# A change to a kernel

A Trainium2 kernel in raw Bass. Each change is traced through the code before it is run; then its result is given, and at the end why.

## The inputs

From the reference program:

~~~python
kernel_name = 'mk_gnn_preln_d1_gnn_r8_98e71b'
_drawn_inputs = setup_inputs
def setup_inputs(seed: int=0):
    np.random.seed(seed)
    _w = jnp.asarray
    def _rec_inputs():
        import jax
        import jax.numpy as jnp
        _gk = jax.random.key(seed)
        x = -0.0005121 + 1.001 * jax.random.normal(jax.random.fold_in(_gk, 1), (12500, 64), jnp.float32)
        _s = jax.random.randint(jax.random.fold_in(_gk, 2), (100000,), 0, 12500, jnp.int32)
        _d = jax.random.randint(jax.random.fold_in(_gk, 3), (100000,), 0, 12500, jnp.int32)
        _loop = jnp.arange(12500, dtype=jnp.int32)
        src = jnp.concatenate([_s, _d, _loop])
        dst = jnp.concatenate([_d, _s, _loop])
        _o = jnp.argsort(dst, stable=True)
        src = src[_o]
        dst = dst[_o]
        edge_weight1 = jax.random.uniform(jax.random.fold_in(_gk, 12), (212500, 1), jnp.float32, 0.0, 0.999999)
        return (x, src, dst, edge_weight1)
    x, src, dst, edge_weight1 = _rec_inputs()
    def _L0_gnn_setup():
        import jax, jax.numpy as jnp
        import numpy as np
        N_NODES = 6250
        N_EDGES = 100000
        NODE_NF = 64
        HIDDEN_NF = 128
        def _linear_params(key, fan_in, fan_out):
            kw, kb = jax.random.split(key)
            bound = 1.0 / np.sqrt(fan_in)
            W = jax.random.uniform(kw, (fan_in, fan_out), minval=-bound, maxval=bound, dtype=jnp.float32)
            b = jax.random.uniform(kb, (fan_out,), minval=-bound, maxval=bound, dtype=jnp.float32)
            return (W, b)
        key = jax.random.key(seed)
        ks = jax.random.split(key, 8)
        h = jax.random.normal(ks[0], (N_NODES, NODE_NF), dtype=jnp.float32)
        row = jax.random.randint(ks[1], (N_EDGES,), 0, N_NODES)
        col = jax.random.randint(ks[2], (N_EDGES,), 0, N_NODES)
        dist = jax.random.uniform(ks[3], (N_EDGES, 1), dtype=jnp.float32)
        eW1, eb1 = _linear_params(ks[4], 2 * NODE_NF + 1, HIDDEN_NF)
        eW2, eb2 = _linear_params(ks[5], HIDDEN_NF, HIDDEN_NF)
        nW1, nb1 = _linear_params(ks[6], HIDDEN_NF + NODE_NF, HIDDEN_NF)
        nW2, nb2 = _linear_params(ks[7], HIDDEN_NF, NODE_NF)
        return {'h': h, 'row': row, 'col': col, 'dist': dist, 'eW1': eW1, 'eb1': eb1, 'eW2': eW2, 'eb2': eb2, 'nW1': nW1, 'nb1': nb1, 'nW2': nW2, 'nb2': nb2}
    _L0_gnn_all = _L0_gnn_setup()
    _L0_gnn_in = {k: v for k, v in _L0_gnn_all.items() if k in ('eW1', 'eb1', 'eW2', 'eb2', 'nW1', 'nb1', 'nW2', 'nb2')}
    del _L0_gnn_all
    return {'x': x, 'src': src, 'dst': dst, 'edge_weight1': edge_weight1, 'L0_gnn_eW1': _L0_gnn_in['eW1'], 'L0_gnn_eb1': _L0_gnn_in['eb1'], 'L0_gnn_eW2': _L0_gnn_in['eW2'], 'L0_gnn_eb2': _L0_gnn_in['eb2'], 'L0_gnn_nW1': _L0_gnn_in['nW1'], 'L0_gnn_nb1': _L0_gnn_in['nb1'], 'L0_gnn_nW2': _L0_gnn_in['nW2'], 'L0_gnn_nb2': _L0_gnn_in['nb2']}
def setup_inputs(seed=0):
    import zlib
    import numpy as np
    out = dict(_drawn_inputs(seed))
    spreads = {}
    factors = {'edge_weight1': 43.543, 'L0_gnn_eb1': 2.706, 'L0_gnn_nb1': 4.602}
    for name, (base, spread) in spreads.items():
        noise = np.random.default_rng([zlib.crc32(name.encode()), seed]).standard_normal(out[name].shape)
        drawn = base * np.exp(spread * noise) if base else spread * noise
        out[name] = jnp.asarray(drawn.astype(out[name].dtype))
    for name, factor in factors.items():
        out[name] = (out[name] * factor).astype(out[name].dtype)
    return out
~~~

## The kernel

This version passes the check below. Parts that the changes do not touch are left out, as marked.

~~~python
import concourse.bass as bass
from concourse import mybir
from contextlib import ExitStack
N, NF, HF = 12500, 64, 128
E = 212500
P = 128
NB = (N + P - 1) // P
NPAD = NB * P
LAST = N - (NB - 1) * P
NBIN = NB + 1
C = 1664
LASTC = E - (P - 1) * C
GC = 4
SC = 32
NS = C // SC
LR = 3
R = 1 << LR
CHB = ((SC * P + NBIN * (R - 1)) // R + NBIN + P - 1) // P
CH = CHB * P
CW = CHB * R
U = 4
NG = 440
NT = NG * U
TRASH = NT * P // R
SIDE0 = TRASH + NS * CH
CPT = P // R
assert E // R + NB * CPT <= NT * CPT
NFC = N // 512
LASTF = (N - NFC * 512) // 4
# ... lines 30 to 35 stand in the diff
PW = NPL * CW
NBT = POSB
NJ = 7
MARK = 0x4000
LOW = 0x1FFF
ROWS = [2 * (j % NJ) + j // NJ for j in range(NBT)]
CB2 = 16
def ge(eng, sem, val):
    if not isinstance(val, int) or val > 0:
        eng.wait_ge(sem, val)
def gnn(nc, x, src, dst, ew, eW1, eb1, eW2, eb2, nW1, nb1, nW2, nb2, out):
    fp32, bf16, i32, fp16 = mybir.dt.float32, mybir.dt.bfloat16, mybir.dt.int32, mybir.dt.float16
    ALU, ACT, AX = mybir.AluOpType, mybir.ActivationFunctionType, mybir.AxisListType
    ds = bass.ds
    rec_d = nc.dram_tensor("rec_d", (SIDE0 + 4 * P, R * 4), fp32).ap()
    rows_d = rec_d[0:TRASH, :].rearrange("c (r w) -> (c r) w", w=4)
    q_d = nc.dram_tensor("q_d", (NPAD, HF), fp32).ap()
    hT_d = nc.dram_tensor("hT_d", (NF, NPAD + P), fp32).ap()
    u_d = nc.dram_tensor("u_d", (HF, NPAD), fp32).ap()
    with ExitStack() as ctx:
        def sb(name, shape, dt):
            return ctx.enter_context(nc.sbuf_tensor(name, shape, dt))
        def sem(name):
            return ctx.enter_context(nc.semaphore(name))
# ... lines 60 to 68 left out
        LATE = sb("LATE", [P, NT], i32)
        BT = LATE[0:1, :]
        LD = LATE[:, 0:ND * P // 2].bitcast(bf16).rearrange("p (k a) -> p k a", a=P)
        BK = LATE[:, ND * P // 2:(ND * P + C) // 2].bitcast(bf16)
        IO4 = LATE[:, (ND * P + C) // 2:(ND * P + C) // 2 + 2 * NBIN].bitcast(bf16).rearrange("p (b r) -> p b r", r=4)
# ... lines 74 to 77 left out
        W1ab = sb("W1ab", [NF, 2, HF], fp32)
        c_bc = sb("c_bc", [P, HF], fp32)
        b2_bc = sb("b2_bc", [P, HF], fp32)
        msk = sb("msk", [P, 3], fp32)
        epsc = sb("epsc", [P, 1], fp32)
        B2 = sb("B2", [P, U, HF], bf16)
        W2 = sb("W2", [HF, HF], fp32)
        eb1c = sb("eb1c", [HF, 1], fp32)
        nb1c = sb("nb1c", [HF, 1], fp32)
        nW1a = sb("nW1a", [NF, HF], fp32)
        nW1b = sb("nW1b", [HF, HF], fp32)
        nW2s = sb("nW2s", [HF, NF], fp32)
        nb2_bc = sb("nb2_bc", [P, NF], fp32)
        P3all = sb("P3", [P, 3 * NPAD], bf16)
        P3 = [P3all[:, q * NPAD:(q + 1) * NPAD] for q in range(3)]
        XA = P3all[:, 0:2 * NFC * 4 * NF].bitcast(fp32).rearrange("p (c f) -> p c f", f=4 * NF)
        UA = P3all[:, 2 * NFC * 4 * NF:2 * NFC * 4 * NF + 2 * NPAD].bitcast(fp32)
        BIG = sb("BIG", [P, NPAD], fp32)
# ... lines 96 to 110 left out
        OREC = NPAD - 16 * CW
# ... lines 112 to 117 left out
        BKN, LO = (P3all[:, a * C:(a + 1) * C] for a in (2, 3))
# ... lines 119 to 124 left out
        def scratch(rows, cols):
            nonlocal o1
            o1 += 2 * cols
            assert o1 <= 3 * NPAD
            return P3all[0:rows, o1 - 2 * cols:o1].bitcast(fp32)
# ... lines 130 to 146 left out
        OB = [t[:, HD * QC:].rearrange("p (l c) -> p l c", c=QC) for t in PLN]
        assert o1 + 2 * (HD + 16) * QC <= 3 * NPAD
        AHEAD = 4
        VO = 2 * NPAD + AHEAD * HF
        CV = (3 * NPAD - VO) // (2 * NPL * SC) * SC
        VALP = [t.bitcast(fp16).rearrange("p (c v k) -> p c v k", v=NPL, k=2)
                for t in (P3all[:, VO:VO + 2 * NPL * CV], VTAIL)]
        assert o1 <= VO and HF % (16 * NPL) == 0
        GA = sb("GA", [P, 4 * U * HF], fp32)
        used = [0]
        def ga(shape, dt):
            o, used[0] = used[0], used[0] + shape[1]
            assert used[0] <= 4 * U * HF
# ... lines 160 to 179 left out
        MSK = ga([P, NJ], i32)
        BITS = ga([P, CB2], i32)
        SELR = ga([P, GC * P], fp32).bitcast(bf16).rearrange("p (h k a) -> p h k a", h=2, a=P)
        CB = 7
        NCH = NB // CB
        XC = [sb(f"XC{j}", [P, CB, NF], fp32) for j in range(2)]
        XM = sb("XM", [P, CB, NF], fp32)
        SQ = sb("SQ", [P, CB, NF], fp32)
        H = [sb(f"H{j}", [P, CB, NF], fp32) for j in range(2)]
        st = sb("st", [P, 4, CB], fp32)
        b2s = XM[:, 0:3, :].rearrange("p a f -> p (a f)").bitcast(bf16).rearrange("p (q f) -> p q f", f=HF)
        b2r = SQ[:, 0:2, :].rearrange("p a f -> p (a f)")
        HT = [sb(f"HT{j}", [NF, CB * P], fp32) for j in range(2)]
        QSall = sb("QS", [P, 2 * CB * HF], fp32)
        QS = [QSall[:, j * CB * HF:(j + 1) * CB * HF].rearrange("p (b f) -> p b f", f=HF) for j in range(2)]
        T32 = QSall[:, 0:C].bitcast(i32)
        BG = 4
        RW = [sb(f"RW{k}", [P, BG * U, 4], fp32) for k in range(2)]
# ... lines 198 to 203 stand in the diff
        OHT = [OHS[:, 2048 + k * 512:2048 + (k + 1) * 512] for k in range(2)]
        ED = sb("ED", [P, 8 * 512], fp32)
        OHf = [ED[:, k * 512:(k + 1) * 512].rearrange("p (u a) -> p u a", a=P) for k in range(4)]
        E1 = [ED[:, (4 + k) * 512:(5 + k) * 512] for k in range(2)]
        E2 = [ED[:, (6 + k) * 512:(7 + k) * 512] for k in range(2)]
        F1 = E1 + E2
        IOJ = ED[:, 0:CH // 2].bitcast(fp16)
        IR = (NT + 15) // 16
        INI = ED[:, 3072:3072 + IR * 4]
        DCI = ED[:, CH:CH + CHB]
        IOT = ED[:, 3584:3584 + NG]
        o1 = CH + CHB
        def ed(cols):
            nonlocal o1
            o1 += cols
            assert o1 <= 3584
            return ED[:, o1 - cols:o1]
        SIDE = [ed(R * 4) for k in range(4)]
        XI, SJ, S1, AIX = ed(NS + 1), ed(NS), ed(NS), ed(NS).bitcast(i32)
        ee3 = ed(NS * 3 // 2).bitcast(bf16).rearrange("p (s k) -> p s k", k=3)
        lT = ed(NS)
        MM = ed(CH // 2 + 1).bitcast(bf16)
        MT = ed(256).bitcast(bf16)
        T16 = [ed(SC * CB2 // 2) for k in range(2)]
        T16b = [t.bitcast(bf16).rearrange("p (c j) -> p c j", j=CB2) for t in T16]
        T16i = [t.bitcast(i32).rearrange("p (c j) -> p c j", j=CB2 // 2) for t in T16]
        BTt = [ed(2 * P).bitcast(bf16) for k in range(2)]
        assert o1 <= 3072
        SELC = ED[:, CH // 2:CH // 2 + 4 * CW].bitcast(bf16).rearrange("p (c b) -> p c b", b=CW)
        assert CH // 2 + 4 * CW <= CH
        banks = [ctx.enter_context(nc.psum_tensor(f"bk{i}", [P, 512], fp32)) for i in range(8)]
        TRb = banks[4][:, 256:512].bitcast(bf16)
        PZ = [banks[2 + k][:, 0:PW] for k in range(2)]
        DZ = [banks[2 + k][:, PW:PW + 3 * CHB] for k in range(2)]
        XTb = banks[6][:, 256:512].bitcast(bf16)
        TPb = [banks[k][:, :].bitcast(bf16)[:, 0:512] for k in range(2)]
        HU = HT[0][:, 0:P]
# ... lines 241 to 252 stand in the diff
        assert NFC % QC3 == 0
        s_fx = [sem(f"s_fx{k}") for k in range(NQ)]
        s_fy = [sem(f"s_fy{k}") for k in range(NQ)]
        s_v = sem("s_v")
        NW = 12
        def blocks(g, engine):
# ... lines 259 to 264 stand in the diff
        OFF = 2 * NU + 6
        NSLOT = NR + NU
        def step(t):
            a = t - t % 2 * (NU + 1)
            i = a // (2 * NU) * 2 + t % 2
            return (i, a % (2 * NU) // 2) if a >= 0 and i < NS // 2 else None
        when = {x: n for n, x in enumerate(x for x in map(step, range(NSLOT)) if x)}
        def batch(b):
            return b // 8, b % 8 * 2
        LEAD = 2
        def ended(t):
            p = step(t) if t >= 0 else None
            return p[0] if p and p[1] == NU - 1 else None
        def bits_at(t):
            if ended(t) is not None:
                return 2 * ended(t)
            if ended(t - 5) is not None:
                return 2 * ended(t - 5) + 1
            return None
        def flip_at(t):
            for d in (2, 3):
                if t % 2 == OFF % 2 and bits_at(t - d) is not None:
                    return bits_at(t - d)
            return None
        def node_steps(parts):
            at = {}
            for q in range(NCH):
                t0 = 24 + 30 * q
                for name, off, f in parts:
                    if off is None:
# ... lines 295 to 300 left out
        def stage_out(e, q):
            e.wait_ge(s["ht"], 2 * (q + 1))
            e.dma_start(hT_d[:, q * CB * P:(q + 1) * CB * P], HT[q % 2][:, :]).then_inc(s_hq[q % 2], 16)
            if q == NCH - 1:
                e.dma_start(hT_d[:, NPAD:NPAD + P], HT[q % 2][:, 0:P]).then_inc(s_hq[q % 2], 16)
            e.wait_ge(s["qc"], CB * (q + 1))
            e.dma_start(q_d[q * CB * P:(q + 1) * CB * P, :].rearrange("(b p) f -> p b f", p=P),
                        QS[q % 2][:, :, :]).then_inc(s_hq[q % 2], 16)
# ... lines 309 to 317 left out
        def _(e):
            e.wait_ge(s["ms"], 3)
            for t, a, sm in ((SRC, src, s["es"]), (DST, dst, s["ed"])):
                for r0, r1 in ((0, 112), (112, P - 1)):
                    e.dma_start(t[r0:r1, :], a[r0 * C:r1 * C].rearrange("(p c) -> p c", c=C)).then_inc(sm, 16)
                e.dma_start(t[P - 1:P, 0:LASTC], a[full:E].rearrange("(p c) -> p c", c=LASTC)).then_inc(sm, 16)
            e.wait_ge(s["ini"], 1)
# ... lines 325 to 327 left out
            for t, a in ((W1ab[:, 0, :], eW1[0:NF, :]), (W1ab[:, 1, :], eW1[NF:2 * NF, :]),
                         (c_bc[:, :], eW1[2 * NF:2 * NF + 1, :].broadcast_to([P, HF])),
                         (b2_bc[:, :], eb2.rearrange("(a n) -> a n", a=1).broadcast_to([P, HF])),
                         (W2[:, :], eW2), (eb1c[:, :], eb1.rearrange("(n a) -> n a", a=1)),
                         (nb1c[:, :], nb1.rearrange("(n a) -> n a", a=1)),
                         (nW1a[:, :], nW1[0:NF, :]), (nW1b[:, :], nW1[NF:NF + HF, :]), (nW2s[:, :], nW2),
                         (nb2_bc[:, :], nb2.rearrange("(a n) -> a n", a=1).broadcast_to([P, NF]))):
                e.dma_start(t, a).then_inc(s["w"], 16)
            def load_x(t, c0, nb, sm):
                rows = x[c0 * P:min(N, (c0 + nb) * P), :]
                k = rows.shape[0] // P
                e.dma_start(t[:, 0:k, :], rows[0:k * P, :].rearrange("(b p) f -> p b f", p=P)).then_inc(sm, 16)
                if k < nb:
                    e.dma_start(t[0:LAST, k, :], rows[k * P:, :]).then_inc(sm, 16)
            def load_next(q):
                ge(e, s["xm"], q - 1)
                if q == NCH - 1:
# ... lines 345 to 351 left out
            load_next(0)
            for t in range(32, OFF + 8 * (NS + 2)):
                q = (t - 32) // 30
                if (t - 32) % 30 == 0 and q <= NCH:
                    if q + 1 < NCH:
                        load_next(q + 1)
                    if q:
                        stage_out(e, q - 1)
                q = (t - OFF - 23) // 8
                if (t - OFF - 23) % 8 == 0 and 0 <= q < NS:
                    side(q)
            for k in range(4):
                e.wait_ge(s[f"scat{k}"], 16 * CHB * (NS // 4))
            e.wait_ge(s["acc"], 16 * (NS + 1))
            rg = rows_d.rearrange("(g u p) w -> p g u w", p=P, u=BG * U)
            def load_rec(i, k):
                ge(e, s["ix"], i * 2 + (k - 1))
                e.dma_start(RW[k][:, :, :], rg[:, ds(i * 2 + k, 1), :, :].rearrange("p a u w -> p (a u) w"))\
# ... lines 370 to 378 stand in the diff
                a, b = q * QC3 * 512, min(NPAD, (q + 1) * QC3 * 512)
                e.dma_start(UA[:, a:b], u_d[:, a:b]).then_inc(s_fx[q], 16)
            def load_nodes(q):
                if q < NQ - 1:
                    e.dma_start(XA[:, q * QC3:(q + 1) * QC3, :],
                                x[q * QC3 * 512:(q + 1) * QC3 * 512, :].rearrange("(c p j) f -> p c (j f)", p=P, j=4))\
                     .then_inc(s_fy[q], 16)
                else:
                    e.dma_start(XL[0:LASTF, :], x[NFC * 512:N, :].rearrange("(p j) f -> p (j f)", j=4))\
                     .then_inc(s_fy[q], 16)
            load_u(0)
            for q in range(NQ):
                if q + 1 < NQ:
                    load_u(q + 1)
                load_nodes(q)
            for q in range(NQ):
                store(e, q)
            e.wait_ge(s["outs"], 16 * NQ)
        @block.gpsimd
        def _(e):
# ... lines 399 to 408 left out
            e.memset(epsc[:, :], EPS).then_inc(s["ep"], 1)
# ... lines 410 to 414 left out
            for t, pat, b0, cm in ((SI[:, :], [[CH, NS]], TRASH, 0), (DCI, [[P, CHB]], 0, 1),
                                   (SJ, [[0, NS // 4], [P, 4]], SIDE0, 1), (IOT, [[1, NG]], 0, 0), (IOJ, [[1, CH]], 0, 0), (IO4[:, :, :], [[1, NBIN], [0, 4]], 0, 0)):
# ... lines 417 to 442 left out
            def join(q):
                e.wait_ge(s[f"sd{q % 4}"], 16 * (q // 4 + 1))
                e.wait_ge(s["acc"], 16 * (q + 1))
                e.indirect_dma_start(rec_d, bass.IndirectOffsetOnAxis(ap=AIX[0:NB, q:q + 1], axis=0),
                                     SIDE[q % 4][0:NB, :], None, compute_op=ALU.add).then_inc(s["acc"], 16)
            for v in range(8 * (NS + 2) + 4):
                if v == 0:
                    clear()
                if v % 8 == 3 and v >= 27:
                    join(v // 8 - 3)
                for q, c in ((v // 8 - 1, v % 8 - 4), (v // 8 - 2, v % 8 + 4)):
                    if 0 <= q < NS and 0 <= c < CHB:
                        scatter(q, c)
            e.wait_ge(s_hq[0], 32 * (NCH // 2))
            e.wait_ge(s_hq[1], 32 * (NCH // 2) + 16)
            def gather(g):
                k = g % 4
                for u in range(U):
                    if u == 0:
# ... lines 462 to 467 stand in the diff
            e.wait_ge(s["ix"], 1)
            for g in range(NG):
                gather(g)
        @block.vector
        def _(e):
            own = [0]
            def link(ins):
                own[0] += 1
                ins.then_inc(s_v, 1)
                e.wait_ge(s_v, own[0])
            def mark(ins):
                own[0] += 1
                ins.then_inc(s_v, 1)
                return own[0]
            e.wait_ge(s["io"], 6)
            iw = INI.rearrange("p (r w) -> p r w", w=4)[:, :, 1:2].bitcast(i32)
            e.tensor_scalar(iw, iw, 13, MARK << 16, ALU.logical_shift_left, ALU.bitwise_or).then_inc(s["ini"], 1)
            link(e.tensor_scalar(identf[:, :], iof[:, :], pidx[:, :], None, ALU.is_equal))
            link(e.tensor_scalar(cl[:, 0:1], pidx[:, :], -4.0, None, ALU.add))
# ... lines 487 to 490 left out
            link(e.tensor_scalar(li, li, 19, MARK << 16, ALU.logical_shift_left, ALU.bitwise_or))
            e.tensor_copy(iob[:, :], Lf)
            e.tensor_scalar(identb[:, :], iof[:, :], pidx[:, :], None, ALU.is_equal)
            e.tensor_scalar(negb[:, :], iof[:, :], pidx[:, :], -1.0, ALU.is_equal, ALU.mult)
            e.tensor_scalar(Um[:, :], iof[:, :], pidx[:, :], None, ALU.is_le)
            e.tensor_scalar(NMI[:, :], iof[:, :], pidx[:, :], -float(2 << 22), ALU.is_equal, ALU.mult)
            link(e.tensor_scalar(Ls[:, :], iof[:, :], pidx[:, :], None, ALU.is_gt))
            for k in range(ND):
                ins = e.scalar_tensor_tensor(out=LD[:, k, :], in0=identf[:, :], scalar=float(1 << (POSB + k)),
                                             in1=Ls[:, :], op0=ALU.mult, op1=ALU.add)
            ins.then_inc(s["cm"], 1)
            e.wait_ge(s["es"], 48)
            for q in range(NQC):
# ... lines 504 to 506 left out
                link(e.tensor_single_scalar(T32[:, cs], T32[:, cs], 15, op=ALU.bitwise_and))
# ... lines 508 to 512 left out
                for b in range(16):
                    ins = e.tensor_scalar(OB[q % 2][:, b, :], LO[:, cs], float(b), None, ALU.is_equal)
                ins.then_inc(s["o1"], 1)
            link(e.tensor_scalar(cl[:, 7:8], pidx[:, :], -16.0, None, ALU.mult))
            link(e.tensor_scalar(BOFF, iof[0:HD, :], cl[0:HD, 7:8], None, ALU.add))
# ... lines 518 to 520 left out
            e.sem_inc(s["sp"], 1)
            e.tensor_scalar(Lf[:, :], iof[:, :], pidx[:, :], None, ALU.is_gt)
            link(e.tensor_scalar(cl[:, 0:1], pidx[:, :], 1.0, None, ALU.add))
# ... lines 524 to 545 left out
            e.tensor_single_scalar(CODE[:, 2:3], CODE[:, 0:1], R - 1, op=ALU.bitwise_and)
# ... lines 547 to 549 left out
            for j, k in ((0, 1), (1, 4)):
                link(e.tensor_tensor(X32[:, CB2 * j:CB2 * (j + 1)], CODE[:, k:k + 1].broadcast_to([P, CB2]), BITS[:, :],
                                     ALU.bitwise_and))
# ... lines 553 to 555 left out
            link(e.tensor_reduce(PC, XF.rearrange("p (t j) -> p t j", j=CB2), axis=AX.X, op=ALU.add))
            link(e.tensor_scalar(XF, XF, 2.0, -1.0, ALU.mult, ALU.add))
            link(e.tensor_tensor(XW, XF.rearrange("p (t j) -> p t j", j=CB2), PWR.rearrange("p (t j) -> p t j", j=CB2), ALU.mult))
            link(e.tensor_scalar(XW[:, :, 2 * NJ:2 * NJ + 1], PC.rearrange("p (t j) -> p t j", j=1), -1.0, 1.0, ALU.mult, ALU.add))
# ... lines 560 to 563 left out
            link(e.tensor_tensor(ccT[:, :], CN2[:, :, 0], CN2[:, :, 1], ALU.add))
            link(e.tensor_tensor_scan(gA[0][:, :], onesf[:, 0:NS], ccT[:, :], 0.0, ALU.mult, ALU.add))
# ... lines 566 to 569 left out
            link(e.scalar_tensor_tensor(out=ccT[:, :], in0=XI[:, 1:NS + 1], scalar=1.0, in1=XI[:, 0:NS],
                                        op0=ALU.add, op1=ALU.subtract))
            e.sem_inc(s["cc"], 1)
            link(e.scalar_tensor_tensor(out=lT, in0=XI[:, 0:NS], scalar=-float(R), in1=gA[1][:, :],
                                        op0=ALU.mult, op1=ALU.add))
# ... lines 575 to 577 left out
            link(e.scalar_tensor_tensor(out=lb2[:, :, 0], in0=lbT[:, :], scalar=float(R), in1=lT,
                                        op0=ALU.mult, op1=ALU.add))
            link(e.tensor_tensor(lb2[:, :, 1], lb2[:, :, 0], CN2[:, :, 0], ALU.add))
# ... lines 581 to 583 left out
            def values(n):
                if n == 0:
                    link(e.tensor_scalar(SRC, SRC, MARK >> 6, (MARK >> 6) + P - 1, ALU.bitwise_or, ALU.bitwise_and))
                elif n == 1:
                    e.wait_ge(s["edc"], 48)
                    link(e.tensor_single_scalar(T32, TWI, 26, op=ALU.logical_shift_right))
# ... lines 590 to 593 left out
                elif n == 3:
                    e.wait_ge(s["ed"], 48)
                    e.tensor_single_scalar(DST, DST, MARK, op=ALU.bitwise_or).then_inc(s["vp"], 1)
                elif n == 4:
                    e.tensor_scalar(T32, TWI, LOW, MARK, ALU.bitwise_and, ALU.bitwise_or).then_inc(s["vp"], 1)
                elif n == 5:
                    link(e.tensor_scalar(TWI, TWI, 13, LOW, ALU.logical_shift_right, ALU.bitwise_and))
                else:
                    e.tensor_single_scalar(TWI, TWI, MARK, op=ALU.bitwise_or).then_inc(s["vp"], 1)
            def block_tiles():
                link(e.tensor_scalar(cli[:, :], XI[:, NS:NS + 1], float(CPT), None, ALU.add))
                link(e.tensor_single_scalar(cli[:, :], cli[:, :], 7 - LR, op=ALU.arith_shift_right))
                link(e.tensor_scalar(cl[:, 4:5], cli[:, :], cl[:, 1:2], None, ALU.mult))
                e.sem_inc(s["tl"], 1)
            def addresses():
                e.wait_ge(s["tb"], 1)
                link(e.tensor_copy(cl[:, 5:6], banks[4][:, 0:1]))
                link(e.tensor_tensor(cl[:, 6:7], cl[:, 5:6], cl[:, 4:5], ALU.add))
                link(e.tensor_scalar(cl[:, 5:6], cl[:, 5:6], float(CPT), None, ALU.mult))
                link(e.tensor_scalar(dd[:, :], XI[:, 0:NS], cl[:, 5:6], None, ALU.add))
                e.tensor_copy(AIX, dd[:, :]).then_inc(s["ai"], 1)
                link(e.tensor_tensor(dd[:, :], dd[:, :], lbT[:, :], ALU.subtract))
                link(e.tensor_scalar(dd[:, :], dd[:, :], cl[:, 1:2], None, ALU.mult))
                link(e.scalar_tensor_tensor(out=dl[:, :], in0=SI[:, :], scalar=cl[:, 2:3], in1=dd[:, :],
                                            op0=ALU.mult, op1=ALU.add))
                e.sem_inc(s["df"], 1)
                link(e.tensor_tensor(S1, SJ, lbT[:, :], ALU.subtract))
                link(e.tensor_scalar(S1, S1, cl[:, 1:2], None, ALU.mult))
                link(e.scalar_tensor_tensor(out=S1, in0=SI[:, :], scalar=cl[:, 2:3], in1=S1,
                                            op0=ALU.mult, op1=ALU.add))
# ... lines 624 to 637 left out
            def bits(c):
                i, h = c // 2, c % 2
                if h == 0:
                    e.wait_ge(s["tt"], when[i, NU - 1] + 1)
                    link(e.tensor_copy(PI[:, :], POS[i % 2][:, :]))
                    link(e.tensor_scalar(PA[:, :], PI[:, :], (1 << NJ) - 1, 8, ALU.bitwise_and, ALU.logical_shift_left))
# ... lines 644 to 646 left out
                e.tensor_tensor(T16i[c % 2][:, :, 0:NJ],
                                PX[:, h * SC:(h + 1) * SC].rearrange("p (c j) -> p c j", j=1).broadcast_to([P, SC, NJ]),
                                MSK[:, :].rearrange("p (c j) -> p c j", c=1).broadcast_to([P, SC, NJ]), ALU.bitwise_and)\
# ... lines 650 to 652 left out
            def colval(m):
# ... lines 654 to 657 left out
                e.tensor_tensor(BV[m % 3].rearrange("p c (v b k) -> p c v b k", v=NPL, k=2),
# ... lines 659 to 661 left out
                                .broadcast_to([P, 8, NPL, CW // 2, 2]), ALU.mult).then_inc(s["bv"], 1)
# ... lines 663 to 666 left out
            def records(q):
# ... lines 668 to 673 left out
                e.tensor_reduce(dsum[:, :], DZ[q % 2].rearrange("p (m k) -> p m k", k=3), axis=AX.X, op=ALU.add)\
                 .then_inc(s["up"], 1)
            def indexed(q):
                e.wait_ge(s["up"], q + 1)
                e.scalar_tensor_tensor(out=IDX[q % 4][:, :], in0=dsum[:, :], scalar=1.0, in1=DCI,
                                       op0=ALU.mult, op1=ALU.add).then_inc(s["dr"], 1)
            def tile_blocks(k, half):
                if half == 0:
                    if k:
                        link(e.tensor_scalar(cl[:, 6:7], cl[:, 6:7], -float(NG), None, ALU.add))
                    e.tensor_scalar(MT[0:NB, 0:NG], IOT[0:NB, :],
                                    cl[0:NB, 6:7], None, ALU.is_ge).then_inc(s["m"], 1)
                else:
                    e.wait_ge(s["mb"], k + 1)
                    link(e.tensor_scalar(BT[0:1, k * NG:(k + 1) * NG], banks[0][0:1, 0:NG],
                                         float(NB - 1), float(HF), ALU.min, ALU.mult))
# ... lines 690 to 692 left out
            def norm1(q, _):
                X = XC[q % 2]
                nx = sum(16 * (1 + (r == NCH - 1)) for r in range(q % 2, q + 1, 2))
                e.wait_ge(s_x[q % 2], nx)
                link(e.tensor_reduce(st[:, 0, :], X[:, :, :], axis=AX.X, op=ALU.add))
                link(e.tensor_scalar(st[:, 1, :], st[:, 0, :], 1.0 / NF, None, ALU.mult))
                ge(e, s["h"], CB * q)
                link(e.tensor_tensor(XM[:, :, :], X[:, :, :], bc(st[:, 1, :]), ALU.subtract))
                e.sem_inc(s["xm"], 1)
                if q == NCH - 3:
                    e.memset(X[:, CB - 1, :], 0.0).then_inc(s["ms"], 1)
            def norm2(q, _):
                e.wait_ge(s["rt"], q + 1)
                link(e.reciprocal(st[:, 3, :], st[:, 3, :]))
                e.sem_inc(s["rcp"], 1)
            node = node_steps(((0, 0, norm1), (0, 3, norm2)))
            e.wait_ge(s["zero"], 16 * 16)
            for t in range(NR + OFF + 4):
# ... lines 711 to 723 left out
                if bits_at(t) is not None:
# ... lines 725 to 745 left out
            for q in range(3):
                link(e.tensor_scalar(b2s[:, q, :], b2s[:, q, :], msk[:, q:q + 1], None, ALU.mult))
            link(e.tensor_tensor(b2s[:, 0, :], b2s[:, 0, :], b2s[:, 1, :], ALU.add))
            link(e.tensor_tensor(b2s[:, 0, :], b2s[:, 0, :], b2s[:, 2, :], ALU.add))
            link(e.tensor_copy(B2[:, :, :], b2s[:, 0:1, :].broadcast_to([P, U, HF])))
# ... lines 751 to 753 left out
            e.memset(AGG[:, OREC:NPAD], 0.0).then_inc(s["ad"], 1)
            def decode(j, k, n, used=None):
                raw = RW[k].bitcast(i32)
                e.wait_ge(s_rec[k], n * 16 + 16)
                if used is not None:
                    e.wait_ge(s["oh"], used)
                    e.wait_ge(s["st"], used)
                e.tensor_scalar(LOWS[k][:, :], raw[:, :, 2], 13, LOW, ALU.logical_shift_right, ALU.bitwise_and)\
                 .then_inc(s["dk"], 1)
                e.tensor_scalar(LI[k][:, :], raw[:, :, 0], 19, 19, ALU.logical_shift_right, ALU.logical_shift_left)
                e.wait_ge(s["dk"], j * 2 + 1)
                e.scalar_tensor_tensor(out=LOWS[k][:, :], in0=raw[:, :, 3], scalar=LOW << 13, in1=LOWS[k][:, :],
                                       op0=ALU.bitwise_and, op1=ALU.bitwise_or).then_inc(s["dk"], 1)
                e.tensor_scalar(IX[k][:, :], raw[:, :, 1], 13, MARK - 1, ALU.logical_shift_right, ALU.bitwise_and)
                e.wait_ge(s["dk"], j * 2 + 2)
                e.scalar_tensor_tensor(out=EW[k][:, :], in0=raw[:, :, 0], scalar=13, in1=LOWS[k][:, :],
                                       op0=ALU.logical_shift_left, op1=ALU.bitwise_or).then_inc(s["ix"], 1)
            def build(g, k, j=None):
                if j is not None:
                    e.wait_ge(s["ix"], j + 1)
                ge(e, s["tp"], g - 3)
                ge(e, s["of"], g - 3)
                li = LI[k // BG][:, :].bitcast(fp32)
                for u in range(U):
# ... lines 778 to 790 stand in the diff
                vs = blocks(g, mybir.EngineType.DVE)
                for u, v in enumerate(vs):
# ... lines 793 to 820 stand in the diff
                return (XA[:, c, :], P) if c < NFC else (XL[0:LASTF, :], LASTF)
            def bias(q):
                e.wait_ge(s_fy[q], 16)
                if q < NQ - 1:
                    t, rows, k = XA[:, q * QC3:(q + 1) * QC3, :].rearrange("p c (j f) -> p (c j) f", f=NF), P, 4 * QC3
                else:
                    t, rows, k = XL[0:LASTF, :].rearrange("p (j f) -> p j f", f=NF), LASTF, 4
                e.tensor_tensor(t, t, nb2_bc[0:rows, :].rearrange("p (a f) -> p a f", a=1).broadcast_to([rows, k, NF]),
                                ALU.add).then_inc(s["fb"], 1)
            def hidden(c):
                w = 512 if c < NFC else 4 * LASTF
                e.wait_ge(s["fz"], c + 1)
                e.wait_ge(s_fx[c // QC3], 16)
                u = UA[:, c * 512:c * 512 + w]
                e.tensor_tensor(u, banks[c % 4][:, 0:w], u, ALU.add).then_inc(s["fa"], 1)
            def finish(c):
                t, rows = chunk(c)
                e.wait_ge(s["fu"], c + 1)
                e.wait_ge(s["fb"], c // QC3 + 1)
                e.tensor_tensor(t, banks[4 + c % 3][0:rows, 0:4 * NF], t, ALU.add).then_inc(s["fo"], 1)
# ... lines 841 to 848 left out
        def _(e):
# ... lines 850 to 887 left out
            e.wait_ge(s["sp"], 1)
# ... lines 889 to 957 left out
            def flip(q, hb):
                if hb == 0:
                    e.wait_ge(s["w"], 16 * 11)
                    e.wait_ge(s["h"], CB * (q + 1))
                    ge(e, s["p3"], CB * q)
                    ge(e, s["qc"], CB * q)
                else:
                    e.wait_ge(s["ht"], 2 * q + 1)
# ... lines 966 to 968 left out
                last.then_inc(s["t1"] if hb else s["hd"], 1)
            def pq(q, b):
                B = q * CB + b
                e.wait_ge(s["ht"], 2 * (q + 1))
                ge(e, s["p3"], B - 1)
                ge(e, s["qc"], B - 1)
                e.matmul(banks[5 + B % 2][:, 0:2 * HF], HT[q % 2][:, b * P:(b + 1) * P],
                         W1ab[:, :, :].rearrange("p a b -> p (a b)"), start=True, stop=True).then_inc(s["pq"], 1)
            def less1(q, b):
                B = q * CB + b
                e.wait_ge(s["qc"], B + 1)
                e.matmul(banks[5 + B % 2][:, 0:HF], negb[:, :], P3[0][:, HF * B:HF * (B + 1)], start=False, stop=True,
                         skip_group_check=True).then_inc(s["r1"], 1)
            def less2(q, b):
                B = q * CB + b
                e.wait_ge(s["p2c"], B + 1)
                e.matmul(banks[5 + B % 2][:, 0:HF], negb[:, :], P3[1][:, HF * B:HF * (B + 1)], start=False, stop=True,
                         skip_group_check=True).then_inc(s["r2"], 1)
            node = node_steps(((0, 6, lambda q, _: flip(q, 0)), (0, 9, lambda q, _: flip(q, 1)), (0, None, pq), (2, None, less1), (4, None, less2)))
            for t in range(NR + OFF + 4):
# ... lines 989 to 1001 left out
                if flip_at(t) is not None:
# ... lines 1003 to 1016 left out
                if NSLOT < t <= NSLOT + 12 and (t - NSLOT - 1) % 3 == 0:
                    k = (t - NSLOT - 1) // 3
                    e.wait_ge(s["m"], k + 1)
                    e.matmul(banks[0][0:1, 0:NG], ones[0:NB, 0:1],
                             MT[0:NB, 0:NG],
# ... lines 1022 to 1024 left out
            def mA(g, k):
# ... lines 1026 to 1028 left out
                for u in range(U):
                    last = e.transpose(tp[:, u * P:(u + 1) * P], OHb[k][:, u, :], identb[:, :])
                last.then_inc(s["tp"], 1)
            def mB(g, k):
                vs = blocks(g, mybir.EngineType.PE)
                e.wait_ge(s["oT"], g + 1)
                e.wait_ge(s["st"], g + 1)
                ge(e, s["e1"], g - 1)
                for u, v in enumerate(vs):
                    z = banks[2 + k % 2][:, u * P:(u + 1) * P]
                    e.matmul(z, G[k * U + u], identf[:, :], is_transpose=True, start=True, stop=False)
                    for q in range(3):
                        last = e.matmul(z, P3[q][:, ds(v, HF)], OHT[k % 2][:, u * P:(u + 1) * P],
                                        start=False, stop=(q == 2))
                last.then_inc(s["z1"], 1)
            def mC(g, k):
# ... lines 1045 to 1048 left out
                for u in range(U):
                    last = e.matmul(z[:, u * HF:(u + 1) * HF], E1[k % 2][:, u * P:(u + 1) * P], W2[:, :],
                                    start=False, stop=(u == U - 1))
                last.then_inc(s["z2"], 1)
            def mD(g, k):
                e.wait_ge(s["e2"], g + 1)
                e.wait_ge(s["of"], g + 1)
                ge(e, s["ad"], (g - 1) * U + 1)
                for u in range(U):
                    last = e.matmul(banks[6 + k % 2][:, u * P:(u + 1) * P], E2[k % 2][:, u * HF:(u + 1) * HF],
                                    OHf[k][:, u, :], start=True, stop=True)
                last.then_inc(s["ap"], 1)
            e.wait_ge(s["p3"], NB)
            e.wait_ge(s["qc"], NB)
# ... lines 1063 to 1078 left out
            for lo, hi in ((1, NB), (NB, NG // 4)):
                with e.Fori(lo, hi) as i:
# ... lines 1081 to 1090 left out
            for g in range(4 * (NG // 4), NG):
# ... lines 1092 to 1095 left out
            mD(NG - 2, (NG - 2) % 4)
            mC(NG - 1, (NG - 1) % 4)
            mD(NG - 1, (NG - 1) % 4)
# ... lines 1099 to 1104 left out
            def outer(c):
                w, rows = (512, P) if c < NFC else (4 * LASTF, LASTF)
# ... lines 1107 to 1109 left out
                for j in range(4):
                    last = e.matmul(banks[4 + c % 3][0:rows, j * NF:(j + 1) * NF], hid[:, j, :],
# ... lines 1112 to 1119 left out
        def _(e):
            e.wait_ge(s["ms"], 3)
            e.wait_ge(s["es"], 48)
            ewf = ew.rearrange("n a -> (n a)")
            for r0, r1 in ((0, 112), (112, P - 1)):
                e.dma_start(TWv[r0:r1, :], ewf[r0 * C:r1 * C].rearrange("(p c) -> p c", c=C)).then_inc(s["edc"], 16)
# ... lines 1126 to 1162 left out
            def root(q, _):
                e.wait_ge(s["xm"], q + 1)
                ge(e, s["rcp"], q)
                for b in range(CB):
                    e.activation(SQ[:, b, :], XM[:, b, :], ACT.Square, accum_out=st[:, 2, b:b + 1]).then_inc(s["var"], 1)
                e.wait_ge(s["var"], CB * (q + 1))
                e.activation(st[:, 3, :], st[:, 2, :], ACT.Sqrt, scale=1.0 / NF, bias=epsc[:, :]).then_inc(s["rt"], 1)
            def scaled(q, _):
                e.wait_ge(s["rcp"], q + 1)
                ge(e, s["t1"], q - 1)
                for b in range(CB):
                    e.activation(H[q % 2][:, b, :], XM[:, b, :], ACT.Relu, scale=st[:, 3, b:b + 1]).then_inc(s["h"], 1)
            def tohT(q, hb):
                if hb == 0 and q >= 2:
                    e.wait_ge(s_hq[q % 2], 32 * (q // 2))
                e.wait_ge(s["t1"] if hb else s["hd"], q + 1)
# ... lines 1179 to 1181 left out
                e.activation(HT[q % 2][:, hb * 512:hb * 512 + n], banks[5][0:NF, 0:n], ACT.Copy).then_inc(s["ht"], 1)
            def split1(q, b):
                B = q * CB + b
                o = HF * B
                e.wait_ge(s["pq"], B + 1)
                z = banks[5 + B % 2]
                e.activation(P3[0][:, o:o + HF], z[:, 0:HF], ACT.Copy)
                e.activation(QS[q % 2][:, b, :], z[:, HF:2 * HF], ACT.Copy).then_inc(s["qc"], 1)
            def split2(q, b):
                B = q * CB + b
                o = HF * B
                e.wait_ge(s["r1"], B + 1)
                e.activation(P3[1][:, o:o + HF], banks[5 + B % 2][:, 0:HF], ACT.Copy).then_inc(s["p2c"], 1)
            def split3(q, b):
                B = q * CB + b
                o = HF * B
                e.wait_ge(s["r2"], B + 1)
                ge(e, s["bv"], min(4 * NS, (B + 1 - AHEAD) * HF // (16 * NPL)))
                e.activation(P3[2][:, o:o + HF], banks[5 + B % 2][:, 0:HF], ACT.Copy).then_inc(s["p3"], 1)
# ... lines 1201 to 1209 left out
            e.wait_ge(s["ep"], 1)
            for t in range(NR + OFF + 4):
# ... lines 1212 to 1214 left out
                if flip_at(t) is not None:
# ... lines 1216 to 1224 left out
            def tcopy(g, k):
                e.wait_ge(s["tp"], g + 1)
                ge(e, s["z1"], g - 1)
                e.activation(OHT[k % 2], TPb[k % 2], ACT.Copy).then_inc(s["oT"], 1)
                ge(e, s["ap"], g - 3)
                e.activation(OHf[k], OHb[k], ACT.Copy).then_inc(s["of"], 1)
            def silu1(g, k):
                e.wait_ge(s["z1"], g + 1)
# ... lines 1233 to 1238 left out
            def load_h(i):
                e.dma_start(HU, hT_d[:, ds(i * P, P)]).then_inc(s["hl"], 16)
            def node_part(i):
# ... lines 1242 to 1245 left out
                e.dma_start(u_d[:, ds(i * P, P)], US).then_inc(s["us"], 16)
                load_h(i + 1)
            e.wait_ge(s["w"], 16 * 11)
            e.wait_ge(s_hq[0], 32 * (NCH // 2))
            e.wait_ge(s_hq[1], 32 * (NCH // 2) + 16)
# ... lines 1251 to 1258 left out
            for lo, hi in ((1, NB), (NB, NG // 4)):
                with e.Fori(lo, hi) as i:
# ... lines 1261 to 1267 left out
            for g in range(4 * (NG // 4), NG):
# ... lines 1269 to 1271 left out
            silu2(NG - 1, (NG - 1) % 4)
# ... lines 1273 to 1295 left out
~~~

## The check

Each version is built for the chip and then run in the instruction-level simulator with its race detector on. The run must end, and the outputs must be finite and agree with the reference within bounds. A version can fail by a data race, a semaphore race, a deadlock, NaN or inf, wrong values, a read of memory that it has not written, or a refusal by the build. The simulator fills memory that was never written with NaN and refuses most reads of bytes that still belong to an earlier tile.

## Change 1, to the kernel above

~~~diff
--- before.py
+++ after.py
@@ -30,6 +30,9 @@
 assert NFC * 512 + 4 * LASTF == N and NG % 8 == 0
 EPS = 1e-5
 POSB = 13
+SG = 16
+SFIRST, SLOT = 16 + 11, 15
+NSPEC = (NG - 8 - SG) // SG
 ND = 24 - POSB
 HC = SC // 2
 NPL = 4
@@ -198,6 +201,9 @@
         LI = [sb(f"LI{k}", [P, BG * U], i32) for k in range(2)]
         EW = [sb(f"EW{k}", [P, BG * U], i32) for k in range(2)]
         IX = [sb(f"IX{k}", [P, BG * U], i32) for k in range(2)]
+        GS = [sb(f"GS{k}", [P, HF], fp32) for k in range(2)]
+        RAWS = LATE[32:32 + NSPEC, 0:4 * P]
+        ROWI = LATE[32:32 + NSPEC, 4 * P:5 * P]
         LOWS = [sb(f"LOWS{k}", [P, BG * U], i32) for k in range(2)]
         G = [GA[:, k * HF:(k + 1) * HF] for k in range(4 * U)]
         OHb = [OHS[:, k * 512:(k + 1) * 512].rearrange("p (u a) -> p u a", a=P) for k in range(4)]
@@ -241,12 +247,13 @@
         US = QS[0][:, 0, :]
         XL = GA[:, 0:4 * NF]
         names = ("hl um uc us fa es sp bt pk oq sm cs rr hc fb cst io w ms ed edc o1 f1 cc lb tl tb df dq m mb o2 p2 tt lbb bi cm vw cb tr tc dc da co vp xs x8 xt sl bv a1 so mm dd dr up rec ai sd0 sd1 sd2 sd3 acc ix "
-                 "xm sq h t1 ht pq p1 r1 r2 p2c p3 rcp ep dk qc fin htd qd ini scat0 scat1 scat2 scat3 "
+                 "xm sq h t1 ht pq p1 r1 r2 p2c p3 rcp ep dk rs ri qc fin htd qd ini scat0 scat1 scat2 scat3 "
                  "oh st ad tp z1 z2 ap oT of e1 e2 zero var rt hd fz fu fo fd outs one").split()
         s = {n: sem("s_" + n) for n in names}
         s_x = [sem(f"s_x{j}") for j in range(2)]
         s_hq = [sem(f"s_hq{j}") for j in range(2)]
         s_rec = [sem(f"s_rec{k}") for k in range(2)]
+        s_row = [sem(f"s_row{k}") for k in range(4)]
         s_g = [sem(f"s_g{k}") for k in range(4 * U)]
         QC3 = 3
         NQ = NFC // QC3 + 1
@@ -259,6 +266,10 @@
             return nc.values_load_multi_w_load_instructions(
                 BT[0:1, ds(g * U, U)], engines=[engine], min_val=0, max_val=(NB - 1) * P,
                 skip_runtime_bounds_check_because="BT is clipped to them when it is made")[1]
+        def special(g, slot):
+            return slot == SLOT and g >= SFIRST and (g - SFIRST) % SG == 0 and (g - SFIRST) // SG < NSPEC
+        def landed(g, slot):
+            return 16 * sum(not special(h, slot) for h in range(slot // U, g + 1, 4))
         block = ctx.enter_context(nc.Block())
         NU = 2 * SC // GC
         NR = NS // 2 * NU
@@ -370,9 +381,30 @@
                  .then_inc(s_rec[k], 16)
             for k in range(2):
                 load_rec(0, k)
-            with e.Fori(1, NG // (2 * BG)) as i:
-                for k in range(2):
-                    load_rec(i, k)
+            r0 = (SFIRST % SG * U + SLOT % U) * P
+            e.dma_start(RAWS, rows_d[0:(NSPEC + 1) * SG * U * P, :].rearrange("(s r) w -> s r w", r=SG * U * P)
+                        [1:NSPEC + 1, r0:r0 + P, :].rearrange("s r w -> s (r w)")).then_inc(s["rs"], 16)
+            def rows(sp, a, b):
+                if a == 0:
+                    ge(e, s["st"], SFIRST + (sp - 2) * SG + 1 if sp >= 2 else 0)
+                for r in range(a, b, 4):
+                    vs = nc.values_load_multi_w_load_instructions(
+                        ROWI[sp:sp + 1, r:r + 4], engines=[mybir.EngineType.SP], min_val=0, max_val=NPAD - 1,
+                        skip_runtime_bounds_check_because="destinations are rows of q_d")[1]
+                    for j, v in enumerate(vs):
+                        e.dma_start(GS[sp % 2][r + j:r + j + 1, :], q_d[ds(v, 1), :]).then_inc(s_row[j], 16)
+            e.wait_ge(s["ri"], 1)
+            e.wait_ge(s_hq[0], 32 * (NCH // 2))
+            e.wait_ge(s_hq[1], 32 * (NCH // 2) + 16)
+            nb = 2
+            for sp in range(NSPEC):
+                for part_ in range(SG // BG):
+                    rows(sp, part_ * P * BG // SG, (part_ + 1) * P * BG // SG)
+                    load_rec(nb // 2, nb % 2)
+                    nb += 1
+            while nb < NG // BG:
+                load_rec(nb // 2, nb % 2)
+                nb += 1
             e.wait_ge(s["z1"], NG)
             e.wait_ge(s["us"], 16 * NB)
             def load_u(q):
@@ -462,6 +494,8 @@
                         ge(e, s["z1"], g - 3)
                     if u == 2 and g + 1 < NG and (g + 1) % BG == 0:
                         e.wait_ge(s["ix"], (g + 1) // BG + 1)
+                    if special(g, k * U + u):
+                        continue
                     e.indirect_dma_start(G[k % 4 * U + u], None, q_d,
                                          bass.IndirectOffsetOnAxis(ap=IX[g // BG % 2][:, k * U + u:k * U + u + 1], axis=0))\
                      .then_inc(s_g[k % 4 * U + u], 16)
@@ -778,13 +812,23 @@
                     w = k % BG * U + u
                     ins = e.tensor_scalar(OHb[k % 4][:, u, :], iob[:, :], li[:, w:w + 1], None, ALU.is_equal)
                 ins.then_inc(s["oh"], 1)
-            def weigh(i, k):
-                ew = EW[k // BG][:, :].bitcast(fp32)
+            def weigh(n, i=None):
+                ew = EW[n // BG % 2][:, :].bitcast(fp32)
                 for u in range(U):
-                    w = k % BG * U + u
-                    e.wait_ge(s_g[k % 4 * U + u], i * 32 + (k // 4 * 16 + 16))
-                    ins = e.scalar_tensor_tensor(out=G[k % 4 * U + u], in0=c_bc[:, :], scalar=ew[:, w:w + 1],
-                                                 in1=G[k % 4 * U + u], op0=ALU.mult, op1=ALU.add)
+                    w = n % BG * U + u
+                    slot = n % 4 * U + u
+                    own = G[slot]
+                    if special(n, slot):
+                        sp = (n - SFIRST) // SG
+                        own = GS[sp % 2]
+                        for q in range(4):
+                            e.wait_ge(s_row[q], (sp + 1) * 4 * P if i is None else i * (8 * P) + (sp + 1) * 4 * P)
+                        e.wait_ge(s["z1"], n - 3 if i is None else i * BODY + (n - 3))
+                    else:
+                        e.wait_ge(s_g[slot], landed(n, slot) if i is None
+                                  else i * (landed(n + BODY, slot) - landed(n, slot)) + landed(n, slot))
+                    ins = e.scalar_tensor_tensor(out=G[slot], in0=c_bc[:, :], scalar=ew[:, w:w + 1], in1=own,
+                                                 op0=ALU.mult, op1=ALU.add)
                 ins.then_inc(s["st"], 1)
             def add(g, k):
                 e.wait_ge(s["ap"], g + 1)
@@ -793,28 +837,31 @@
                     e.wait_ge(s["ad"], g * U + (u + 1))
                     e.tensor_tensor(AGG[:, ds(v, P)], banks[6 + k % 2][:, u * P:(u + 1) * P],
                                     AGG[:, ds(v, P)], ALU.add).then_inc(s["ad"], 1)
+            def run(n, i=None):
+                g, b = (n, 0) if i is None else (i * BODY + n, i * (BODY // BG))
+                m = n + 1
+                if m < NG:
+                    build(g + 1, m % 8, b + m // BG if m % BG == 0 else None)
+                weigh(n, i)
+                if n >= 2:
+                    add(g - 2, (n - 2) % 4)
+                if m % BG == 0 and n + 5 < NG:
+                    decode(b + m // BG + 1, (m // BG + 1) % 2, (m // BG + 1) // 2 if i is None else i * (BODY // 8) + (m // BG + 1) // 2,
+                           g + 1)
+            BODY = 2 * SG
             decode(0, 0, 0)
             decode(1, 1, 0)
             build(0, 0, 0)
-            for k in range(8):
-                build(k + 1, (k + 1) % 8, (k + 1) // BG if (k + 1) % BG == 0 else None)
-                weigh(0, k)
-                if k >= 2:
-                    add(k - 2, k % 4)
-                if k % BG == BG - 1:
-                    decode(2 + k // BG, k // BG, 1, k + 1)
-            with e.Fori(1, NG // 8 - 1) as i:
-                for k in range(8):
-                    build(i * 8 + (k + 1), (k + 1) % 8, i * 2 + (k + 1) // BG if (k + 1) % BG == 0 else None)
-                    weigh(i, k)
-                    add(i * 8 + (k - 2), k % 4)
-                    if k % BG == BG - 1:
-                        decode(i * 2 + (2 + k // BG), k // BG, i + 1, i * 8 + (k + 1))
-            for g in range(NG - 8, NG):
-                if g + 1 < NG:
-                    build(g + 1, (g + 1) % 8, (g + 1) // BG if (g + 1) % BG == 0 else None)
-                weigh(g // 8, g % 8)
-                add(g - 2, (g - 2) % 4)
+            e.wait_ge(s["rs"], 16)
+            e.tensor_scalar(ROWI, RAWS.rearrange("s (r w) -> s r w", w=4)[:, :, 1], 13, MARK - 1,
+                            ALU.logical_shift_right, ALU.bitwise_and).then_inc(s["ri"], 1)
+            for n in range(SG):
+                run(n)
+            with e.Fori(0, (NG - 8 - SG) // BODY) as i:
+                for n in range(SG, SG + BODY):
+                    run(n, i)
+            for n in range(NG - 8, NG):
+                run(n)
             for g in (NG - 2, NG - 1):
                 add(g, g % 4)
             def chunk(c):
~~~

### Trace

1. The diff, hunk by hunk.
 - Constants: `SG = 16`, `SFIRST = 27`, `SLOT = 15`, and `NSPEC = (440-8-16)//16 = 26`.
 - Buffers: `GS[0..1]` [128,128] fp32. `RAWS` and `ROWI` are views of `LATE`, partitions 32..57, columns 0..511 and 512..639.
 - Semaphores: `rs`, `ri` and four `s_row`. Helpers: `special` and `landed`.
 - SP: one DMA into `RAWS`; `rows()` fetches 128 single `q_d` rows per special tile. The record loop is unrolled and interleaved with it.
 - GpSimd: `gather` skips special tiles.
 - Vector: `weigh(n, i)` takes special tiles from `GS`. The loop is regrouped as 16 + 13×32 + 8 through `run`.

2. Which tiles are special? Slot 15 means `g % 4 == 3` and `u == 3`. The values of g are 27, 43, ..., 427. On GpSimd `k = g % 4`, so `k*U+u` is the same slot number that `weigh` computes as `n % 4 * U + u`. The two sides skip the same tiles.

3. Does `RAWS` fetch the right records? `r0 = (11*4+3)*128 = 6016`. One s-step is 16·4·128 = 8192 rows. s = 1 gives tile (16+11)·4+3, which is g = 27, u = 3. The last end is 27·8192 = 221184, within `NT*P` = 225280. The offset and range are right.

4. `ROWI` producers: Vector waits `rs` at 16, decodes word 1 with the same shift and mask as `IX`, and increments `ri`. SP holds on `e.wait_ge(s["ri"], 1)` before its first `ROWI` read. The earlier contents of those `LATE` bytes (`LD`, `BK`, `IO4`) belong to the placement phase. SP waited for every `scat` and `acc` before this point, although some placement lines are left out. `BT` is partition 0 only, so it is disjoint.

5. `q_d` reads on SP: both `s_hq` waits for the full counts stand before `rows`. Each `q_d` row is stored by then.

6. Regrouped counts.
 - n = 3: `decode(2, 0, 1, 4)`, as the old code had.
 - n = 19 in trip i: block 8i+6, parity 0, load number 4i+3, right for that block.
 - Trip 12, n = 47: g = 431 decodes block 109, the last one. At n = 435, `n + 5 < NG` is false.
 - Slot 15 in the loop: n = 19 gives a window (19,51] holding 27 and 43, so the difference is 6·16. n = 47 gives (47,79] holding 59 and 75, the same difference. Thus `landed` is linear per trip.

7. `G[15]` at a special tile: could Vector overwrite it while PE still reads the previous use? `weigh` waits `z1` at `n - 3`, meaning `mB(n-4)` is done. The next gather into the slot waits through `ge(e, s["z1"], g - 3)`. Both ends are ordered.

8. Can `GS[sp % 2]` be overwritten too early? `rows(sp, 0, ..)` waits `st >= SFIRST + (sp-2)*SG + 1`. For sp = 2 that is 28, so `weigh(27)`, the reader of `GS[0]`, has finished. The buffer reuse closes there.

9. Could this gate deadlock? rows(2) needs weigh(27), so record block 6. By then load_rec has issued nb up to 9. `load_rec(nb)` needs `ix >= nb-1`, which lags what Vector can decode. The waits run forward and no cycle appears.

10. Now the `s_row` counts. Each special tile gives every `s_row[j]` 32 DMAs of +16, that is 512. `weigh(27)` waits `s_row[q] >= 512`, and `weigh(43)` waits 1024. In the loop the term is `i*1024 + (sp+1)*512`. The totals agree. Does reaching the total prove that the proper DMAs landed?

11. Run SP for sp = 0 and 1. For sp = 0, `rows` issues four parts of 32 rows, interleaved with record loads nb = 2..5, whose waits are `ix` >= 1, 2, 3, 4. For sp = 1 the `st` gate is absent: `ge(e, ... if sp >= 2 else 0)` skips a zero. So rows(1) starts once `ix >= 4`. Block 3 is decoded at n = 7, long before weigh(27). The last part of rows(1) follows nb = 8, `ix >= 7`. Block 6 is decoded at n = 19, still before n = 27.

12. Hence all 128 DMAs of rows(1), adding to the same four semaphores, may be issued before Vector passes `s_row[q] >= 512` for rows(0). Nothing on SP waits for `s_row`. With up to 1024 of increments outstanding, 512 can be made of increments from both sets while a row of `GS[0]` is still missing.

13. Does one queue order the completions? The Trainium skill's page on DMA says completion is not FIFO per issuing engine. It also warns that two in-flight DMAs sharing one semaphore can satisfy the earlier wait with the later one's increments. It asks for one semaphore per in-flight slot. Splitting `s_row` by `j` does not separate sp from sp+1, since every `j` receives increments from both.

14. Middle trip, sp = 10: its gate is `st >= 156`, so weigh(155), special 8, is done. Special 9 is at g = 171. The last part of rows(10) follows nb = 44, `ix >= 43`. Block 42 is decoded at n = 163, before 171. The overlap repeats. At sp = 25 the parts again precede weigh(411) of sp = 24. Only the final special, at 427, has no later rows in flight.

15. Contrast with the other DMA streams: `s_rec[k]` is per parity, and `load_rec` waits on an `ix` that follows the previous wait on that semaphore. `s_g` is per slot and held by `z1`. `s_fx` and `s_fy` are one per load. Unlike these, `s_row` shares its count between live buffers.

16. Remaining places: `GS` adds 1 KiB per partition, and the total cannot be formed from the printed lines. Vector operands are SBUF tensors with a per-partition scalar, and the `ROWI` operands both start at partition 32. No build fault shows.

17. Weighing: arithmetic, slots, buffer reuse and deadlock checks hold. The remaining fault is `s_row[q] >= 512` in `weigh`, which increments of rows(0) and rows(1) can both meet, from the first special on. It carries a possible stale read of `GS`, but the ambiguous wait comes first. The forecast is a semaphore race.

Verdict before the run: it fails with a semaphore race (chance of passing: 13 in 100).

### Result

The version was refused by the build.

~~~text
ValueError: only gpsimd can initiate dmas that cast (dtypes that differ, or float32r to float32r), but attempted to cast in_=AP(tensor=DRamTensorHandle(name='rec_d', shape=VecI64([68608, 32]), dtype=dt.float32, base_partition=0, manual_sbuf_range=None, manual_base_name=None, donated_from=None), offset=56832, ap=[[32768, 26], [1, 512]], const_val=None, runtime_checks=(), dep_tracking_offset=None) to out=AP(tensor=SBTensorHandle(name='LATE', shape=VecI64([128, 1760]), dtype=dt.int32, base_partition=0, manual_sbuf_range=None, manual_base_name=None, donated_from=None), offset=56320, ap=[[1760, 26], [1, 512]], const_val=None, runtime_checks=(), dep_tracking_offset=None)
  line 1341, in kernel: gnn(nc, *args, out)
  line 328, in gnn: @block.sync
  line 385, in _: e.dma_start(RAWS, rows_d[0:(NSPEC + 1) * SG * U * P, :].rearrange("(s r) w -> s r w", r=SG * U * P)
~~~

## Trying a fix

The message refuses a DMA on `block.sync` that casts: `in_` is `rec_d`, float32, pattern `[[32768, 26], [1, 512]]`; `out` is `LATE`, int32, offset 56320 = 32·1760, so `RAWS`. `LATE` is declared `i32`, `RAWS` slices it without a bitcast, and change 1 hands it straight to `e.dma_start`. Step 16 missed this. A repair must copy bits, not convert them. Viewing the destination as fp32 does so and leaves the integer decode into `ROWI` as written, as `RW` is loaded in fp32 and read through `bitcast(i32)`. Behind the refusal stands the fault of step 12: `s_row` counts rows(0) and rows(1) together. It is mended too: the same four semaphores are dealt out as two for each `GS` buffer, so no semaphore is added.

~~~diff
--- before.py
+++ after.py
@@ -383,5 +383,5 @@
                 load_rec(0, k)
             r0 = (SFIRST % SG * U + SLOT % U) * P
-            e.dma_start(RAWS, rows_d[0:(NSPEC + 1) * SG * U * P, :].rearrange("(s r) w -> s r w", r=SG * U * P)
+            e.dma_start(RAWS.bitcast(fp32), rows_d[0:(NSPEC + 1) * SG * U * P, :].rearrange("(s r) w -> s r w", r=SG * U * P)
                         [1:NSPEC + 1, r0:r0 + P, :].rearrange("s r w -> s (r w)")).then_inc(s["rs"], 16)
             def rows(sp, a, b):
@@ -393,5 +393,5 @@
                         skip_runtime_bounds_check_because="destinations are rows of q_d")[1]
                     for j, v in enumerate(vs):
-                        e.dma_start(GS[sp % 2][r + j:r + j + 1, :], q_d[ds(v, 1), :]).then_inc(s_row[j], 16)
+                        e.dma_start(GS[sp % 2][r + j:r + j + 1, :], q_d[ds(v, 1), :]).then_inc(s_row[sp % 2 * 2 + j % 2], 16)
             e.wait_ge(s["ri"], 1)
             e.wait_ge(s_hq[0], 32 * (NCH // 2))
@@ -822,6 +822,7 @@
                         sp = (n - SFIRST) // SG
                         own = GS[sp % 2]
-                        for q in range(4):
-                            e.wait_ge(s_row[q], (sp + 1) * 4 * P if i is None else i * (8 * P) + (sp + 1) * 4 * P)
+                        for q in range(2):
+                            e.wait_ge(s_row[sp % 2 * 2 + q], (sp // 2 + 1) * 8 * P if i is None
+                                      else i * (8 * P) + (sp // 2 + 1) * 8 * P)
                         e.wait_ge(s["z1"], n - 3 if i is None else i * BODY + (n - 3))
                     else:
~~~

Both sides of the record copy are now float32, so nothing is cast. Each `s_row` semaphore serves one `GS` buffer and gains 64·16 = 1024 = `8 * P` per special tile. A loop trip holds one special of each parity, so the waits rise by 1024 a trip. The `st` gate orders rows(sp) after the wait for sp-2. The semaphore count is unchanged. The risks left are the many register loads on SP and readers of `LATE` in left-out lines. Chance of passing: 77 in 100.

The patched version was refused by the build.

~~~text
TypeError: 'SBTensorHandle' object is not an instance of 'AP'
  line 505, in gnn: @block.vector
  line 863, in _: run(n, i)
  line 846, in run: weigh(n, i)
  line 831, in weigh: ins = e.scalar_tensor_tensor(out=G[slot], in0=c_bc[:, :], scalar=ew[:, w:w + 1], in1=own,
~~~

### A second try, on top of the first

The first try's two faults are gone as far as the build shows: the sync block, with the record copy, is built, and the build now stops in the vector block. Another fault that the refusal hid appears. `scalar_tensor_tensor` in `weigh` gets an `SBTensorHandle` where it needs an `AP`. Of its operands, `G[slot]` is a slice of `GA`, `c_bc[:, :]` and `ew[:, w:w + 1]` are slices, but `own = GS[sp % 2]` is the bare result of `sb`. It is reached inside `Fori` at n = 27, the first special tile, since the first 16 tiles have none. The line comes from change 1. A repair has to supply the whole buffer as a view, `GS[sp % 2][:, :]`. The row copies on SP already slice `GS`, and `RAWS` and `ROWI` are slices of `LATE`, so no other printed use has the slip.

~~~diff
--- before.py
+++ after.py
@@ -821,5 +821,5 @@
                     if special(n, slot):
                         sp = (n - SFIRST) // SG
-                        own = GS[sp % 2]
+                        own = GS[sp % 2][:, :]
                         for q in range(2):
                             e.wait_ge(s_row[sp % 2 * 2 + q], (sp // 2 + 1) * 8 * P if i is None
~~~

The view has the shape [128, 128] of `G[slot]` and names the same bytes, so the operand types agree and the arithmetic is unchanged. The waits before it, 1024 per special tile on two `s_row` semaphores of its own buffer, and `z1` at n - 3, still cover the reads and the write. The run itself is now tested for the first time: the race check of `LATE` against left-out lines and the wait sums inside the loop remain as risks. Chance of passing: 80 in 100.

The patched version passed the check.

The run confirms that the patched version builds and passes; it was not run on a chip. The patch cures the cast, the bare `GS` handle and, by the counts, the shared `s_row` wait, though no run tested that hunk alone. It gives up no overlap. The bitcast could stand in `RAWS` itself, undone for `ROWI`. The second try's "two faults are gone as far as the build shows" says too much: the build could show that only of the cast, since a refusal says nothing about the `s_row` counts. Its "first 16 tiles" should read 16 groups: `for n in range(SG)` runs 16 groups of `U = 4`, so 64 tiles.

## Why change 1 failed

A DMA between two dtypes is a conversion, even where only raw bits are meant to move. The rule stands in the message, and the Trainium skill's DMA page says the same: a cast during DMA is SWDGE only, issued from GpSimd.

Before the change, the record load on this queue had fp32 on both sides. The integer view was taken only afterwards, on Vector.

The runs showed a second fault: a Vector operand has to be an access pattern. A tensor handle becomes one when it is sliced.

On a chip. The build refuses this version, so no program exists and nothing reaches a chip.

The trace in hindsight. Step 3 closed with "The offset and range are right" without comparing the dtypes. Step 16 then said "No build fault shows" after looking at the size of `GS` and at Vector operands. It called those operands SBUF tensors and did not notice that `own = GS[sp % 2]` was a bare handle, which the first try's run exposed. Step 17 carried the miss on when it called `s_row` the remaining fault and forecast a semaphore race.

The fault named in steps 10 to 17, rows(0) and rows(1) sharing `s_row[j]`, never reached the simulator. Its counts hold: 32 DMAs of 16 give 512 per semaphore. In the patched version each semaphore serves one `GS` buffer, and 64 DMAs of 16 give the awaited 1024. The `st` gate orders rows(sp) after the wait for sp-2, so no semaphore there counts two sets of rows in flight together.

Step 4 let the earlier use of the `LATE` bytes rest partly on `scat` and `acc` waits, whose increments are printed only in part. It also named `BK` and `IO4` for those bytes, but `LD` spans columns 0 to 703 and the other two start after it, so of the three only `LD` lies under `RAWS` and `ROWI`.

To carry over. For each DMA added on a queue other than gpsimd, compare the dtypes of both sides as the DMA takes them, following each view through its bitcasts back to its base tensor; a buffer declared int32 that receives fp32 records needs a bitcast, and a float32r destination always counts as a cast. For each operand added to a compute instruction, check that it is a sliced view and not the bare tensor.
